# A change to a kernel

A Trainium2 kernel in raw Bass. Each change is traced through the code before it is run; then its result is given, and at the end why.

## The inputs

From the reference program:

~~~python
kernel_name = 'mk_prb_d1_jaxref_r4_58ec1c'
~~~

The reference program's inputs, by name, type and shape:

~~~text
L0_attn_inputs_q: float32 [16, 512, 256]
L0_attn_Wq: float32 [256, 256]
L0_attn_bq: float32 [256]
L0_attn_Wk: float32 [256, 256]
L0_attn_bk: float32 [256]
L0_attn_Wv: float32 [256, 256]
L0_attn_bv: float32 [256]
L0_attn_Wo: float32 [256, 256]
L0_attn_bo: float32 [256]
L0_ffn_w_in: float32 [1024, 256]
L0_ffn_w_out: float32 [256, 512]
L0_ffn_w1: float32 [1024, 256]
L0_ffn_w2: float32 [8, 256, 512]
L0_ffn_wg: float32 [2, 256]
L0_ffn_we: float32 [8, 256]
L0_ffn_gb: float32 [2]
L0_ffn_eb: float32 [8]
~~~

## The kernel

This version passes the check below. Parts that the changes do not touch are left out, as marked.

~~~python
import numpy as np
import concourse.bass as bass
from concourse import mybir
from contextlib import ExitStack
def layer_program(nc, x, w_k, w_v, w_q, w_o, w_in, w_out, w_exp, w_rt, b_q, b_kl, b_vo,
                  c_stay, c_round, out):
    f32, f32r, bf16, i32 = mybir.dt.float32, mybir.dt.float32r, mybir.dt.bfloat16, mybir.dt.int32
    ALU = mybir.AluOpType
    ACT = mybir.ActivationFunctionType
    AX = mybir.AxisListType.X
    P = 128
    B, S, D = 16, 512, 256
    N = B * S
    TB = S // P
    DC = D // P
    HC = 4
    E = 8
    NCLS = 12
    PAIRS = [(j, i) for j in range(4) for i in range(j + 1, 4)]
    NSLOT = 32
    TILES = (N + NCLS * (P - 1)) // P
    NH = (TILES + TB - 1) // TB
    NT = NH * TB
    GT = 2 * TB
    NG = (TILES + GT - 1) // GT
    LAST_TILES = TILES - (NG - 1) * GT
    CAP = N + P
    SENT = NCLS * CAP
    ROWS = SENT + P
    H1 = 512
    W1 = 2 * 1024
    UNIT = E * HC * D // B
    KS = 7
    EPS_LN, EPS_N = 1e-5, 1e-6
    h_d = nc.dram_tensor("h_d", (ROWS, H1), f32, kind="Internal").ap()
    tab_d = nc.dram_tensor("tab_d", (ROWS, 4), i32, kind="Internal").ap()
    ctx = ExitStack()
    with ctx:
        def sb(name, shape, dt):
            return ctx.enter_context(nc.sbuf_tensor(name, shape, dt))
        def sem(name):
            return ctx.enter_context(nc.semaphore(name))
        def pair(name, shape):
            return sb(name + "_hi", shape, f32r), sb(name + "_lo", shape, f32r)
        KL = D + 10
# ... lines 46 to 52 left out
        xt = sb("xt", [P, TB, D], f32)
        res = sb("res", [P, TB, D], f32)
        xn = xt
        xnT_hi, xnT_lo = pair("xnT", [P, DC, S])
# ... lines 57 to 59 left out
        phik = sb("phik", [P, TB, D], f32)
# ... lines 61 to 67 left out
        NROW = 16 + 4 * NSLOT
        stay = sb("stay", [P, 2 * P + DC * 32 + NROW + 11], f32)
        ident = stay[:, 0:P]
# ... lines 71 to 128 left out
        idx_cur = sb("idx_cur", [P, 2, TB], i32)
        hs = [phik[:, 0:2, :].rearrange("p t d -> p (t d)"), phik[:, 2:4, :].rearrange("p t d -> p (t d)"),
              expt[:, 0, :], expt[:, 1, :]]
        hb = [xt[:, 0:2, :].rearrange("p t d -> p (t d)"), xt[:, 2:4, :].rearrange("p t d -> p (t d)"),
              kb[:, 0:2, :].rearrange("p t d -> p (t d)"), kb[:, 2:4, :].rearrange("p t d -> p (t d)")]
        hT = [phiq[:, n, :].rearrange("p (j k) -> p j k", j=HC) for n in range(2)]
        rh_hi = [xnT_hi[:, n, :].rearrange("p (j k) -> p j k", j=HC) for n in range(2)] + [h_hi[:, n, :].rearrange("p (j k) -> p j k", j=HC) for n in range(2)]
# ... lines 136 to 148 left out
        bank = [ctx.enter_context(nc.psum_tensor(f"bank{i}", [P, 512], f32)) for i in range(8)]
# ... lines 150 to 169 left out
        t_done = sem("t_done")
# ... lines 171 to 173 left out
        hid_done = sem("hid_done")
        rh_done = sem("rh_done")
# ... lines 176 to 178 left out
        nb_done = sem("nb_done")
        m_done = sem("m_done")
        y_done = sem("y_done")
        info_done = sem("info_done")
        thi = sem("thi")
# ... lines 184 to 192 left out
        mhi_rdy = sem("mhi_rdy")
        kvT_rdy = sem("kvT_rdy")
        xn_rdy = sem("xn_rdy")
        tlo = sem("tlo")
        kb_rdy = sem("kb_rdy")
        phik_rdy = sem("phik_rdy")
        phiq_rdy = sem("phiq_rdy")
# ... lines 200 to 208 left out
        qn_rdy = sem("qn_rdy")
        qlo_rdy = sem("qlo_rdy")
        mlo_rdy = sem("mlo_rdy")
        base_rdy = sem("base_rdy")
# ... lines 213 to 221 left out
        res_rdy = sem("res_rdy")
        hlo_rdy = sem("hlo_rdy")
        row_st = sem("row_st")
        hs_st = sem("hs_st")
# ... lines 226 to 237 left out
        def wait(e, s, n):
            if not isinstance(n, int) or n > 0:
                e.wait_ge(s, n)
        def wait_apart(e, s, n):
            wait(e, s, n)
            if not isinstance(n, int):
                e.sem_inc(passed, 1)
        def rows_of(engine, first, n):
            return nc.values_load_multi_w_load_instructions(at_i[:, bass.ds(first, n)], [engine], min_val=0, max_val=SENT,
                                                            skip_runtime_bounds_check_because="tile_list sums one slot or none for each tile")[1]
        def first_row(b):
            return isinstance(b, int) and b == 0
        def rounds(e, body, n):
            body(0, False)
            with e.Fori(1, n - 1) as i:
                body(i, False)
            body(n - 1, True)
        def flat(buf):
            return buf[:, :, :].rearrange("p t n -> p (t n)")
        def by_chunk(cols, n):
            return cols.rearrange("p (c n) -> p c n", n=n)
# ... lines 259 to 272 left out
        def out_rows(b):
            return out[bass.ds(b * S, S), :].rearrange("(t p) d -> p t d", p=P)
        def x_rows(b):
            return x[bass.ds(b, 1), :, :].rearrange("o (t p) d -> p (o t) d", p=P)
        def mm3(e, to, w_hi, w_lo, m_hi_, m_lo_, first_, last_, free=False):
            e.matmul(to, w_hi, m_hi_, start=first_, stop=False, skip_group_check=free)
            e.matmul(to, w_hi, m_lo_, start=False, stop=False, skip_group_check=free)
            return e.matmul(to, w_lo, m_hi_, start=False, stop=last_, skip_group_check=free)
        def pieces(e, at, t, first):
            for i in range(first, first + 2):
                e.dma_start(hb[t][32 * i:32 * i + 32, :].rearrange("p (b f) -> p b f", b=TB),
                            h_d[bass.ds(at, P), i * P:(i + 1) * P].rearrange("(b p) f -> p b f", b=TB)).then_inc(h_ld[t], 16)
        @block.sync
        def _(sp):
            sp.dma_start(xt[:, :, :], x[0, :, :].rearrange("(t p) d -> p t d", p=P)).then_inc(x_ld, 16)
            def loads(done, pairs, stage):
                for to, of in [(buf, of) for buf, of, _, _ in stage] + pairs:
                    sp.dma_start(to, of).then_inc(done, 16)
# ... lines 291 to 298 left out
            sp.dma_start(tab_d[SENT:ROWS, :], fill[:, 0, :]).then_inc(fill_st, 16)
            def load(b, last):
                if not last:
                    sp.wait_ge(t_done, DC * (b + 1))
                    sp.dma_start(xt[:, :, :], x_rows(b + 1)).then_inc(x_ld, 16)
                if first_row(b):
                    sp.wait_ge(ffn_split, 1)
                else:
                    wait_apart(sp, base_rdy, DC * b)
                    sp.dma_start(out_rows(b - 1), res[:, :, :]).then_inc(base_st, 16)
                    wait_apart(sp, base_st, 16 * b)
                sp.dma_start(res[:, :, :], x_rows(b)).then_inc(r_ld, 16)
                if first_row(b):
                    sp.wait_ge(w1_split, 1)
                    loads(out_w_ld, [], stage_out)
                    sp.wait_ge(ffn_split, 3)
                else:
                    sp.wait_ge(wexp_split, b)
                sp.dma_start(wstage[:, 0:UNIT], w_exp[:, bass.ds(b * UNIT + W1, UNIT)]).then_inc(w_ld, 16)
            rounds(sp, load, B)
            sp.wait_ge(zero_set, 1)
            sp.wait_ge(ends_rdy, 1)
            for n in range(NCLS + 1):
# ... lines 322 to 332 left out
            sp.wait_ge(fill_st, 16 * (NCLS + 1))
            sp.wait_ge(row_st, 16 * TB * B)
            sp.wait_ge(hs_st, 16 * TB * B)
            sp.wait_ge(t_done, DC * B)
            def tiles_in(q):
                wait_apart(sp, tab_ld, 16 * TB * q)
                rows_at = rows_of(mybir.EngineType.SP, q * TB, TB)
                for t in range(TB):
                    at = rows_at[t]
                    if first_row(q) and t == 2:
                        sp.wait_ge(qlo_rdy, DC * B)
                    wait_apart(sp, tr_done, TB * q + t - 3)
                    pieces(sp, at, t, 0)
                    sp.dma_start(tab[:, bass.ds(q * TB + t, 1), :].rearrange("p t w -> p (t w)"),
                                 tab_d[bass.ds(at, P), :]).then_inc(tab_ld, 16)
            tiles_in(0)
            sp.wait_ge(base_rdy, DC * B)
            sp.dma_start(out_rows(B - 1), res[:, :, :]).then_inc(base_st, 16)
            with sp.Fori(1, NH) as q:
                tiles_in(q)
        @block.tensor
        def _(pe):
            def transposes(b):
                pe.wait_ge(xn_rdy, b + 1)
                for c in range(DC):
                    for t in range(TB):
                        mm = pe.transpose(bank[2 + 2 * c][:, t * P:(t + 1) * P], xn[:, t, c * P:(c + 1) * P], ident)
                    mm.then_inc(t_done, 1)
            w1_hi = wexp_hi[:, 0:W1].rearrange("p (c n) -> p c n", c=DC)
            w1_lo = wexp_lo[:, 0:W1].rearrange("p (c n) -> p c n", c=DC)
            def hidden(j, banks):
                for half in range(2):
                    lo = half * 512 + j * P
                    for c in range(DC):
                        mm = mm3(pe, bank[banks[half]][:, :], win_hi[:, c, lo:lo + P], win_lo[:, c, lo:lo + P],
                                 xnT_hi[:, c, :], xnT_lo[:, c, :], c == 0, c == DC - 1)
                mm.then_inc(hid_done, 1)
            def routed(t, banks):
                for half in range(2):
                    for c in range(DC):
                        mm = mm3(pe, bank[banks[half]][:, :], xnT_hi[:, c, t * P:(t + 1) * P], xnT_lo[:, c, t * P:(t + 1) * P],
                                 w1_hi[:, c, half * H1:(half + 1) * H1], w1_lo[:, c, half * H1:(half + 1) * H1], c == 0, c == DC - 1)
                mm.then_inc(rh_done, 1)
            def batch(b, last):
                for t in range(TB):
# ... lines 378 to 421 left out
                W = NSLOT
# ... lines 423 to 454 left out
                for c in range(DC):
                    mm = pe.matmul(bank[(6, 2)[c]][:, :], spread[:, c, :], qn_hi[:, 1, :], start=True, stop=True)
                    mm.then_inc(nb_done, 1)
                pe.wait_ge(rg_rdy, TB * b + 3)
                hidden(2, (3, 7))
                if last:
                    pe.wait_ge(info_rdy, 1)
                    pe.wait_ge(rank_rd, B)
                    for n in range(3):
                        mm = pe.matmul(bank[5][0:1, n * NT:(n + 1) * NT], info[0:NT, n:n + 1], ident[0:NT, 0:NT],
                                       start=True, stop=True)
                    mm.then_inc(info_done, 1)
                pe.wait_ge(rg_rdy, TB * (b + 1))
                hidden(3, (0, 1))
                pe.wait_ge(mlo_rdy, b + 1)
                pe.wait_ge(qn_rdy, DC * (b + 1))
                if not last:
                    transposes(b + 1)
                def y(t):
                    return bank[5 + t // 2][:, (t % 2) * D:(t % 2 + 1) * D]
                pe.wait_ge(rank_rd, b + 1)
# ... lines 476 to 479 left out
                for js in ((0, 1), (2,)):
                    pe.wait_ge(hlo_rdy, HC * b + js[-1] + 1)
                    for t in range(TB):
                        for j in js:
                            mm3(pe, y(t), h_hi[:, j, t * P:(t + 1) * P], h_lo[:, j, t * P:(t + 1) * P],
                                wout_hi[:, j, :], wout_lo[:, j, :], t % 2 == 0 and j == 0, False, True)
                pe.wait_ge(qlo_rdy, DC * (b + 1))
                pe.wait_ge(hlo_rdy, HC * (b + 1))
                for t in range(TB):
                    for c in range(DC):
# ... lines 490 to 493 left out
                    if t % 2 == 1:
                        mm.then_inc(y_done, 1)
            pe.wait_ge(kv_w_ld, 16 * 4)
            transposes(0)
            pe.wait_ge(w_split, 1)
            rounds(pe, batch, B)
            pe.wait_ge(wexp_split, B)
# ... lines 501 to 503 left out
            expert_regs = [nc.alloc_registers(f"expert{n}", [mybir.EngineType.PE]) for n in range(2 * GT)]
            def experts_in(q, half):
                nc.regs_load(expert_regs[2 * TB * half:2 * TB * (half + 1)],
                             experts_i[:, bass.ds(q * TB, TB), :].rearrange("p t n -> p (t n)"))
            def group(g, last):
                tiles = LAST_TILES if last else GT
                for t in range(tiles):
                    at = [nc.snap(r, [mybir.EngineType.PE], min_val=0, max_val=(E - 1) * HC * D)
                          for r in expert_regs[2 * t:2 * t + 2]]
                    wait(pe, ysum, GT * g + t - 7)
                    if first_row(g) and t in (5, 6):
                        pe.wait_ge(base_rdy, DC * B - 6 + t)
                    pe.wait_ge(tlo2, GT * g + t + 1)
                    for n in range(2):
# ... lines 518 to 522 left out
                        if n == 0 and t % TB == 0 and not last:
                            experts_in(2 * g + t // TB + 1, 1 - t // TB)
                    mm.then_inc(sw_done, 1)
            experts_in(0, 0)
            rounds(pe, group, NG)
        @block.scalar
        def _(act):
            def high_parts(stage):
                for buf, _, hi, _ in stage:
                    act.copy(hi, buf).then_inc(w_round, 1)
            def t_high(b):
                for c in range(DC):
                    act.wait_ge(t_done, DC * b + c + 1)
                    wait(act, hid_done, HC * b)
                    wait(act, rh_done, TB * b)
                    act.copy(xnT_hi[:, c, :], bank[2 + 2 * c][:, :]).then_inc(thi, 1)
            def silu(b, j, gate_bank):
                act.wait_ge(hid_done, HC * b + j + 1)
                wait(act, hlo_rdy, HC * b + j - 1)
                act.activation(gated[:, j % 2, :], bank[gate_bank][:, :], ACT.Silu).then_inc(sil_rdy, 1)
            def high(b, j):
                act.wait_ge(gate_rdy, HC * b + j + 1)
                act.copy(h_hi[:, j, :], gated[:, j % 2, :]).then_inc(hhi_rdy, 1)
            def routed_silu(b, t, gate_bank):
                act.wait_ge(rh_done, TB * b + t + 1)
                act.activation(hs[t], bank[gate_bank][:, :], ACT.Silu).then_inc(rsil_rdy, 1)
            def batch(b, last):
                if first_row(b):
                    act.wait_ge(w_split, 2)
                    act.wait_ge(const_set, 1)
                for i in range(2):
                    act.wait_ge(v_done, 2 * b + i + 1)
                    wait(act, acc_done, b)
                    act.copy(v[:, 2 * i:2 * i + 2, :, 0:P],
                             bank[7 if i == 0 else 0][:, :].rearrange("p (t c n) -> p t c n", t=2, c=DC)).then_inc(v_rdy, 1)
                    act.wait_ge(kb_rdy, TB * b + 2 * i + 2)
                    wait(act, hs_st, 16 * TB * b)
                    src = kb[:, 2 * i:2 * i + 2, :].rearrange("p t n -> p (t n)")
                    act.activation(expt[:, i, :], src, ACT.Relu, scale=-1.0).then_inc(neg_rdy, 1)
                    act.wait_ge(neg_rdy, 4 * b + i + 1)
                    act.activation(expt[:, i, :], expt[:, i, :], ACT.Exp, scale=-1.0).then_inc(ek_rdy, 1)
                act.wait_ge(lg_rdy, b + 1)
                act.activation(ex[:, :, :], lg[:, :, :], ACT.Exp).then_inc(ex_rdy, 1)
                for o in range(DC):
                    act.wait_ge(q_done, DC * b + o + 1)
                    act.wait_ge(phik_rdy, 2 * b + o + 1)
                    act.activation(expt[:, o, :], bank[4 + o][:, :], ACT.Relu, bias=nbq[:, o:o + 1], scale=-1.0).then_inc(neg_rdy, 1)
                    act.activation(relut[:, o, :], bank[4 + o][:, :], ACT.Relu, bias=bq[:, o:o + 1])
                    act.wait_ge(neg_rdy, 4 * b + o + 3)
                    act.activation(expt[:, o, :], expt[:, o, :], ACT.Exp, scale=-1.0).then_inc(eq_rdy, 1)
                wait(act, y_done, DC * b)
                if first_row(b):
                    act.wait_ge(w1_split, 2)
                silu(b, 0, 6)
                high(b, 0)
                silu(b, 1, 0)
                high(b, 1)
                act.wait_ge(acc_done, b + 1)
                act.wait_ge(phiq_rdy, DC * (b + 1))
                routed_silu(b, 0, 3)
                act.wait_ge(kvt_done, b + 1)
                act.copy(kvT[:, :, :].rearrange("p c n -> p (c n)"), bank[2][:, 0:DC * P]).then_inc(kvT_rdy, 1)
                routed_silu(b, 1, 0)
                routed_silu(b, 2, 3)
                act.wait_ge(m_done, b + 1)
                act.copy(m_hi[:, :, :].rearrange("p c n -> p (c n)"), bank[4][:, :]).then_inc(mhi_rdy, 1)
                routed_silu(b, 3, 0)
                for c in range(DC):
                    act.wait_ge(qn_rdy, DC * b + c + 1)
                    act.copy(qn_hi[:, c, :], qn[:, c, :]).then_inc(qhi_rdy, 1)
                silu(b, 2, 3)
                high(b, 2)
                silu(b, 3, 0)
                high(b, 3)
                if not last:
                    t_high(b + 1)
            act.wait_ge(kv_w_ld, 16 * 4)
            high_parts(stage_kv)
            act.wait_ge(q_w_ld, 16 * 4)
            high_parts(stage_q)
            t_high(0)
            act.wait_ge(in_w_ld, 16 * 2)
            high_parts(stage_in)
            act.wait_ge(w1_ld, 16 * 2)
            high_parts(stage_w1[:1])
            rounds(act, batch, B)
            def high_tile(t, g):
                act.wait_ge(tr_done, GT * g + t + 1)
                wait(act, sw_done, GT * g + t - 3)
                act.copy(rh_hi[t % TB], hT[t % 2]).then_inc(thi2, 1)
            def group(g, last):
                tiles = LAST_TILES if last else GT
                if not last:
                    rows_at = rows_of(mybir.EngineType.Activation, g * GT + TB, GT)
                for t in range(tiles):
                    if not first_row(g) or t > 0:
                        if first_row(g) and t == 2:
                            act.wait_ge(y_done, DC * B)
                        high_tile(t, g)
                    if not last:
                        pieces(act, rows_at[t], t % TB, 2)
            act.wait_ge(infoi_rdy, 1)
            act.wait_ge(zero_st, 16 * (NCLS + 1))
            act.wait_ge(hs_st, 16 * TB * B)
            act.wait_ge(t_done, DC * B)
            rows_at = rows_of(mybir.EngineType.Activation, 0, TB)
            for t in range(2):
                pieces(act, rows_at[t], t, 2)
            act.wait_ge(hid_done, HC * B)
            act.wait_ge(rh_done, TB * B)
            high_tile(0, 0)
            act.wait_ge(qlo_rdy, DC * B)
# ... lines 635 to 638 left out
        def _(dve):
            LN_LINKS, RT_LINKS = 2, 21
            PER = LN_LINKS + RT_LINKS
            state = [0, 0]
            def start(n):
                state[:] = n, 0
            def link(ins):
                ins.then_inc(v_link, 1)
                state[1] += 1
                dve.wait_ge(v_link, state[0] + state[1])
            def norm(b):
                dve.wait_ge(x_ld, 16 * (b + 1))
                for t in range(TB):
                    ins = dve.bn_stats(stats[:, t, :], xt[:, t, :])
                link(ins)
                if not isinstance(b, int):
                    dve.sem_inc(passed, 1)
                for t in range(TB):
                    ins = dve.bn_aggr(mv[:, t, :], stats[:, t, :])
                link(ins)
                dve.tensor_scalar(var[:, :], mv[:, :, 1], EPS_LN, None, ALU.add).then_inc(var_rdy, 1)
            def normalise(b):
                dve.wait_ge(rstd_rdy, b + 1)
                for t in range(TB):
                    ins = dve.tensor_scalar(xn[:, t, :], xt[:, t, :], mv[:, t, 0:1], rstd[:, t:t + 1], ALU.subtract, ALU.mult)
                ins.then_inc(xn_rdy, 1)
            def t_low(b):
                for c in range(DC):
                    dve.wait_ge(thi, DC * b + c + 1)
                    dve.tensor_tensor(xnT_lo[:, c, :], bank[2 + 2 * c][:, :], xnT_hi[:, c, :].bitcast(f32), ALU.subtract).then_inc(tlo, 1)
            def logits_in(b):
                dve.wait_ge(kb_rdy, TB * (b + 1))
                link(dve.tensor_tensor(lmax[:, :, 0], lg[:, :, 0], lg[:, :, 1], ALU.max))
                link(dve.tensor_reduce(lmax[:, :, 1:3], lg[:, :, 2:10].rearrange("p t (g e) -> p t g e", g=2), AX, ALU.max))
                dve.tensor_tensor(lg[:, :, 0:2], lg[:, :, 0:2], lmax[:, :, 0:1].broadcast_to([P, TB, 2]), ALU.subtract)
                l8 = lg[:, :, 2:10].rearrange("p t (g e) -> p t g e", g=2)
                dve.tensor_tensor(l8, l8, lmax[:, :, 1:3].unsqueeze(3).broadcast_to([P, TB, 2, 4]), ALU.subtract).then_inc(lg_rdy, 1)
            wj = w4[:, :, :].unsqueeze(3).broadcast_to([P, TB, 4, 4])
            wi = w4[:, :, :].unsqueeze(2).broadcast_to([P, TB, 4, 4])
# ... lines 678 to 705 left out
            def ranks_in(b):
                dve.wait_ge(rt_done, b + 1)
                dve.tensor_tensor(rank[:, :, :], rank_bank, run[:, :].unsqueeze(1).broadcast_to([P, TB + 1, NSLOT]),
                                  ALU.add).then_inc(rank_rd, 1)
            def table_rows(b):
                wait(dve, row_st, 16 * TB * b)
                wait(dve, hs_st, 16 * TB * b)
                dve.wait_ge(rank_rd, b + 1)
                wts = rows[:, :, :].bitcast(f32)
                q = cmq[:, :, :, :].rearrange("p t j i -> p t (j i)")
                dve.tensor_copy(run[:, :], rank[:, TB, :])
                link(dve.tensor_tensor(cmq[:, :, :, :], cmp[:, :, :, :], wj, ALU.mult))
                dve.tensor_tensor(rank[:, 0:TB, :], rank[:, 0:TB, :], oh[:, :, :], ALU.mult)
                link(dve.tensor_reduce(wts[:, :, 1], q, AX, ALU.add))
                dve.tensor_reduce(pos[:, :], rank[:, 0:TB, :], AX, ALU.add)
                link(dve.tensor_tensor(cmq[:, :, :, :], cmp[:, :, :, :], wi, ALU.mult))
                routed_gate(b, 0, 4)
                dve.tensor_copy(pos_i[:, :], pos[:, :])
                dve.tensor_copy(rows[:, :, 0], tok[:, :])
                link(dve.tensor_reduce(wts[:, :, 2], q, AX, ALU.add))
                dve.tensor_scalar(tok[:, :], tok[:, :], float(S), None, ALU.add).then_inc(row_rdy, 1)
            def gate(b, j, up_bank):
                dve.wait_ge(sil_rdy, HC * b + j + 1)
                dve.tensor_tensor(gated[:, j % 2, :], gated[:, j % 2, :], bank[up_bank][:, :], ALU.mult).then_inc(gate_rdy, 1)
            def routed_gate(b, t, up_bank):
                dve.wait_ge(rsil_rdy, TB * b + t + 1)
                dve.tensor_tensor(hs[t], hs[t], bank[up_bank][:, :], ALU.mult).then_inc(rg_rdy, 1)
            def batch(b, last):
                start(LN_LINKS + PER * b)
                def k_in(t):
                    dve.wait_ge(k_done, TB * b + t + 1)
                    dve.tensor_tensor(kb[:, t, :], bank[t][:, 0:D], bk, ALU.add)
                    dve.tensor_tensor(lg[:, t, :], bank[t][:, D:KL], brt, ALU.add).then_inc(kb_rdy, 1)
                def phi_k(i):
                    dve.wait_ge(ek_rdy, 2 * b + i + 1)
                    wait(dve, acc_done, b)
                    wait(dve, hs_st, 16 * TB * b)
                    dve.scalar_tensor_tensor(phik[:, 2 * i:2 * i + 2, :].rearrange("p t n -> p (t n)"),
                                             kb[:, 2 * i:2 * i + 2, :].rearrange("p t n -> p (t n)"), 0.0,
                                             expt[:, i, :], ALU.max, ALU.add).then_inc(phik_rdy, 1)
                for t in range(TB):
                    k_in(t)
                phi_k(0)
                logits_in(b)
                phi_k(1)
                probabilities(b)
                wait(dve, rt_done, b)
                best_two(b)
                if first_row(b):
                    dve.wait_ge(ffn_split, 2)
                for o in range(DC):
                    dve.wait_ge(eq_rdy, DC * b + o + 1)
                    wait(dve, nb_done, 3 * (b - 1) + 1)
                    dve.tensor_tensor(phiq[:, o, :], expt[:, o, :], relut[:, o, :], ALU.add).then_inc(phiq_rdy, 1)
                acc = bank[2][:, 0:DC * (P + 1)].rearrange("p (c n) -> p c n", c=DC)
# ... lines 761 to 780 left out
                    dve.wait_ge(rank_rd, B)
                    dve.tensor_copy(ends, rank[0:1, TB, :]).then_inc(ends_rdy, 1)
                table_rows(b)
                routed_gate(b, 1, 1)
                dve.wait_ge(nb_done, 3 * b + 1)
                dve.tensor_scalar(rn, bank[6][:, 0:P], EPS_N, None, ALU.max).then_inc(kstep, 1)
                dve.wait_ge(kstep, KS * b + 4)
# ... lines 788 to 794 left out
                                  own_block.unsqueeze(2).broadcast_to([P, TB, P]), ALU.mult).then_inc(rn_rdy, 1)
                if last:
                    tile_list()
                else:
                    norm(b + 1)
                routed_gate(b, 2, 7)
                dve.wait_ge(mhi_rdy, b + 1)
                mflat = "p c n -> p (c n)"
                dve.tensor_tensor(m_lo[:, :, :].rearrange(mflat), bank[4][:, :], m_hi[:, :, :].rearrange(mflat).bitcast(f32),
                                  ALU.subtract).then_inc(mlo_rdy, 1)
                routed_gate(b, 3, 1)
                for c in range(DC):
                    dve.wait_ge(nb_done, 3 * b + 2 + c)
                    dve.tensor_tensor(qn[:, c, :], phiq[:, c, :], bank[(6, 2)[c]][:, :], ALU.mult).then_inc(qn_rdy, 1)
                if not last:
                    normalise(b + 1)
                gate(b, 2, 7)
                for c in range(DC):
                    dve.wait_ge(qhi_rdy, DC * b + c + 1)
                    dve.tensor_tensor(qn_lo[:, c, :], qn[:, c, :], qn_hi[:, c, :].bitcast(f32), ALU.subtract).then_inc(qlo_rdy, 1)
                if last:
                    dve.wait_ge(info_done, 1)
                    dve.tensor_copy(experts_i.rearrange("p t n -> p n t"), bank[5][0:1, 0:2 * NT].rearrange("p (n t) -> p n t", n=2))
                    dve.tensor_copy(at_i, bank[5][0:1, 2 * NT:3 * NT]).then_inc(infoi_rdy, 1)
                gate(b, 3, 1)
                if not last:
                    t_low(b + 1)
                if last:
                    for t in range(2):
                        transposed(t, 0)
                    for t in range(2):
                        low(t, 0)
                dve.wait_ge(res_rdy, b + 1)
                for n in range(2):
                    dve.wait_ge(y_done, DC * b + n + 1)
                    two = res[:, 2 * n:2 * n + 2, :].rearrange("p t d -> p (t d)")
                    dve.tensor_tensor(two, two, bank[5 + n][:, :], ALU.add).then_inc(base_rdy, 1)
            def tile_list():
                dve.wait_ge(v_link, LN_LINKS + PER * (B - 1) + RT_LINKS)
                steps = [0]
                def step(ins):
                    ins.then_inc(t_link, 1)
                    steps[0] += 1
                    dve.wait_ge(t_link, steps[0])
                step(dve.scalar_tensor_tensor(cnt_i[:, :], run[:, :], float(P - 1), slot_row, ALU.add, ALU.subtract))
                step(dve.tensor_single_scalar(cnt_i[:, :], cnt_i[:, :], 7, ALU.arith_shift_right))
                dve.memset(sums[:, :, 0:NSLOT], 0.0)
                step(dve.tensor_copy(sums[:, 0, NSLOT:], cnt_i[:, :]))
                a, k = 0, 1
                while k < NSLOT:
                    step(dve.tensor_tensor(sums[:, 1 - a, NSLOT:], sums[:, a, NSLOT:],
                                           sums[:, a, NSLOT - k:2 * NSLOT - k], ALU.add))
                    a, k = 1 - a, 2 * k
                first, end = sums[:, a, NSLOT - 1:2 * NSLOT - 1], sums[:, a, NSLOT:]
                step(dve.tensor_scalar(memb[:, :], first, part, None, ALU.is_le))
                step(dve.scalar_tensor_tensor(memb[:, :], end, part, memb[:, :], ALU.is_gt, ALU.mult))
                dve.tensor_tensor(memt[:, 0, :], memb[:, :], slot_ea, ALU.mult)
                dve.tensor_tensor(memt[:, 1, :], memb[:, :], slot_eb, ALU.mult)
                step(dve.scalar_tensor_tensor(memt[:, 2, :], first, -float(P), slot_rel, ALU.mult, ALU.add))
                step(dve.scalar_tensor_tensor(memt[:, 2, :], memt[:, 2, :], part128, memb[:, :], ALU.add, ALU.mult))
                step(dve.tensor_reduce(info[:, 0:3], memt, AX, ALU.add))
                dve.tensor_scalar(info[:, 2:3], info[:, 2:3], float(SENT), None, ALU.add).then_inc(info_rdy, 1)
            def low_parts(stage, n):
                for buf, _, hi, lo in stage:
                    n += 1
                    dve.wait_ge(w_round, n)
                    ins = dve.tensor_tensor(lo, buf, hi.bitcast(f32), ALU.subtract)
                ins.then_inc(w_split, 1)
            def transposed(t, g):
                dve.wait_ge(h_ld[t % TB], 64 * (2 * g + t // TB + 1))
                wait(dve, tlo2, GT * g + t - 1)
                dve.transpose(hT[t % 2].rearrange("p j (b k) -> p b j k", b=TB),
                              hb[t % TB].rearrange("p (b j k) -> p b j k", b=TB, j=HC)).then_inc(tr_done, 1)
            def low(t, g):
                dve.wait_ge(thi2, GT * g + t + 1)
                dve.tensor_tensor(rh_lo[t % TB], hT[t % 2], rh_hi[t % TB].bitcast(f32), ALU.subtract).then_inc(tlo2, 1)
            dve.memset(triones[:, 1, :], 1.0)
            dve.memset(v[:, :, :, P:P + 1], 1.0)
            start(0)
            norm(0)
            normalise(0)
            low_parts(stage_kv, 0)
            t_low(0)
            low_parts(stage_q, len(stage_kv))
            dve.wait_ge(q_w_ld, 16 * 4)
            dve.wait_ge(kv_w_ld, 16 * 4)
# ... lines 881 to 888 left out
            def add(t, g, n):
                wts = cur[:, t // TB, t % TB, :].bitcast(f32)
                if n == 0:
                    dve.tensor_scalar(ring[t], bank[t][:, 0:D], wts[:, 1:2], None, ALU.mult).then_inc(ystep, 1)
                else:
                    dve.scalar_tensor_tensor(ring[t], bank[t][:, D:2 * D], wts[:, 2:3], ring[t],
                                             ALU.mult, ALU.add).then_inc(ysum, 1)
            def ahead(step, t, g, last):
                if not last or t < LAST_TILES:
                    if t < GT:
                        step(t, g)
                    else:
                        step(t - GT, g + 1)
            def group(g, last):
                tiles = LAST_TILES if last else GT
                for t in range(tiles):
                    wait(dve, out_st[t], 16 * g)
                    dve.wait_ge(cur_rdy, 2 * g + t // TB + 1)
                    dve.wait_ge(sw_done, GT * g + t + 1)
                    add(t, g, 0)
                    ahead(low, t + 3, g, last)
                    dve.wait_ge(ystep, GT * g + t + 1)
                    add(t, g, 1)
                    ahead(transposed, t + 4, g, last)
# ... lines 913 to 919 left out
        def _(pool):
# ... lines 921 to 925 left out
            def reciprocal_root(b):
                pool.wait_ge(var_rdy, b + 1)
                pool.tensor_tensor(rstd[:, :], var[:, :], mhalf[:, :], ALU.pow).then_inc(rstd_rdy, 1)
            def low(j, n, hhi, hlo):
                pool.wait_ge(hhi, n + 1)
                for half in range(2):
                    cols = slice(half * 256, half * 256 + 256)
                    ins = pool.tensor_tensor(h_lo[:, j, cols], gated[:, j % 2, cols], h_hi[:, j, cols].bitcast(f32), ALU.subtract)
                ins.then_inc(hlo, 1)
            def split(n, to, cols):
                wait_apart(pool, w_ld, 16 * (n + 1))
                half = cols // 2
                for k in range(2):
                    ins = pool.tensor_copy(wexp_hi[:, bass.ds(to + k * half, half)], wstage[:, k * half:(k + 1) * half])
                ins.then_inc(g_link, 1)
                pool.wait_ge(g_link, n + 1)
                for k in range(2):
                    ins = pool.tensor_tensor(wexp_lo[:, bass.ds(to + k * half, half)], wstage[:, k * half:(k + 1) * half],
                                             wexp_hi[:, bass.ds(to + k * half, half)].bitcast(f32), ALU.subtract)
                ins.then_inc(wexp_split, 1)
            def batch(b, last):
                def scatter(d, src, t, done):
                    pool.indirect_dma_start(d, bass.IndirectOffsetOnAxis(ap=pos_i[:, t:t + 1], axis=0), src, None).then_inc(done, 16)
                pool.wait_ge(r_ld, 16 * (b + 1))
                for t in range(TB):
                    ins = pool.tensor_tensor(res[:, t, :], res[:, t, :], bo, ALU.add)
                ins.then_inc(res_rdy, 1)
                split(b, b * UNIT + W1, UNIT)
                if last:
                    pool.wait_ge(wexp_split, B)
                    pool.memset(zeros, 0.0).then_inc(zero_set, 1)
                low(0, HC * b, hhi_rdy, hlo_rdy)
                low(1, HC * b + 1, hhi_rdy, hlo_rdy)
                if first_row(b):
                    pool.wait_ge(fill_st, 16 * (NCLS + 1))
                wait_apart(pool, row_rdy, b + 1)
                for t in range(TB):
                    scatter(tab_d, rows[:, t, :], t, row_st)
                if not last:
                    reciprocal_root(b + 1)
                for t in range(TB):
                    wait_apart(pool, rg_rdy, TB * b + t + 1)
                    scatter(h_d, hs[t], t, hs_st)
                low(2, HC * b + 2, hhi_rdy, hlo_rdy)
                low(3, HC * b + 3, hhi_rdy, hlo_rdy)
            reciprocal_root(0)
            def cut_in(of, n):
                return [of[:, k * 256:(k + 1) * 256] for k in range(n)]
            def low_part(buf, hi, lo, done):
                for b_, h_, l_ in zip(cut_in(buf, 4), cut_in(hi, 4), cut_in(lo, 4)):
                    ins = pool.tensor_tensor(l_, b_, h_.bitcast(f32), ALU.subtract)
                ins.then_inc(done, 1)
            def high_part(buf, hi):
                for b_, h_ in zip(cut_in(buf, 4), cut_in(hi, 4)):
                    ins = pool.tensor_copy(h_, b_)
                ins.then_inc(pool_set, 1)
# ... lines 982 to 996 left out
            def entries(g, half):
                wait_apart(pool, tab_ld, 16 * TB * (2 * g + half + 1))
                for t in range(TB):
                    wait_apart(pool, out_st[TB * half + t], 16 * g)
                pool.tensor_copy(cur[:, half, :, :], tab[:, bass.ds((2 * g + half) * TB, TB), :]).then_inc(cur_rdy, 1)
                wait_apart(pool, cur_rdy, 2 * g + half + 1)
                pool.tensor_copy(idx_cur[:, half, :], cur[:, half, :, 0]).then_inc(idxc_rdy, 1)
            def scatter(g, t):
                if t % TB == 0:
                    wait_apart(pool, idxc_rdy, 2 * g + t // TB + 1)
                wait_apart(pool, ysum, GT * g + t + 1)
                pool.indirect_dma_start(out, bass.IndirectOffsetOnAxis(ap=idx_cur[:, t // TB, t % TB:t % TB + 1], axis=0), ring[t], None,
                                        bounds_check=N - 1, oob_is_err=False, compute_op=ALU.add).then_inc(out_st[t], 16)
            def group(g, last):
                for t in range(LAST_TILES if last else GT):
                    scatter(g, t)
                    if not last and t == 1:
                        entries(g, 1)
                    if not last and t == 5:
                        entries(g + 1, 0)
# ... lines 1017 to 1021 left out
def constants():
    P, D, N = 128, 256, 8192
    p = np.arange(P)
    ident = np.eye(P, dtype=np.float32)
# ... lines 1026 to 1030 left out
    spread = np.ascontiguousarray(np.tile(heads.transpose(2, 1, 0), (4, 1, 1)))
# ... lines 1032 to 1044 left out
def kernel(**inputs):
    import concourse.bacc as bacc
    from concourse.bass_utils import run_bass_kernel_spmd
    a = {k: np.asarray(v) for k, v in inputs.items()}
    def chunks(w):
        k, n = w.shape
        return np.ascontiguousarray(w.reshape(k // 128, 128, n).transpose(1, 0, 2))
    def every(b):
        return np.ascontiguousarray(np.broadcast_to(b, (128, b.size)))
    w1 = a["L0_ffn_w1"].reshape(2, 4, 4, 32, 256).transpose(0, 2, 1, 3, 4).reshape(1024, 256)
    w1 = chunks(w1.T).reshape(128, -1)
    w2 = np.ascontiguousarray(a["L0_ffn_w2"].transpose(0, 2, 1).reshape(8, 4, 128, 256).transpose(2, 0, 1, 3)).reshape(128, -1)
    arrays = {
        "x": a["L0_attn_inputs_q"],
        "w_k": chunks(a["L0_attn_Wk"]),
        "w_v": chunks(a["L0_attn_Wv"]),
        "w_q": chunks(a["L0_attn_Wq"]),
        "w_o": chunks(a["L0_attn_Wo"]),
        "w_in": chunks(a["L0_ffn_w_in"].T),
        "w_out": chunks(a["L0_ffn_w_out"].T),
        "w_exp": np.concatenate([w1, w2], 1),
        "w_rt": chunks(np.concatenate([a["L0_ffn_wg"], a["L0_ffn_we"]], 0).T),
        "b_q": np.ascontiguousarray(a["L0_attn_bq"].reshape(2, 128).T),
        "b_kl": every(np.concatenate([a["L0_attn_bk"], a["L0_ffn_gb"], a["L0_ffn_eb"]])),
        "b_vo": every(np.concatenate([a["L0_attn_bv"], a["L0_attn_bo"]])),
# ... lines 1070 to 1073 left out
    args = [nc.dram_tensor(k, v.shape, mybir.dt.from_np(v.dtype), kind="ExternalInput").ap() for k, v in arrays.items()]
    args.append(nc.dram_tensor("out", (8192, 256), mybir.dt.float32, kind="ExternalOutput").ap())
# ... lines 1076 to 1079 left out
~~~

## The check

Each version is built for the chip and then run in the instruction-level simulator with its race detector on. The run must end, and the outputs must be finite and agree with the reference within bounds. A version can fail by a data race, a semaphore race, a deadlock, NaN or inf, wrong values, a read of memory that it has not written, or a refusal by the build. The simulator fills memory that was never written with NaN and refuses most reads of bytes that still belong to an earlier tile.

## Change 1, to the kernel above

~~~diff
--- before.py
+++ after.py
@@ -34,6 +34,7 @@
     EPS_LN, EPS_N = 1e-5, 1e-6
     h_d = nc.dram_tensor("h_d", (ROWS, H1), f32, kind="Internal").ap()
     tab_d = nc.dram_tensor("tab_d", (ROWS, 4), i32, kind="Internal").ap()
+    xn_d = nc.dram_tensor("xn_d", (S, D), f32, kind="Internal").ap()
     ctx = ExitStack()
     with ctx:
         def sb(name, shape, dt):
@@ -129,6 +130,8 @@
         idx_cur = sb("idx_cur", [P, 2, TB], i32)
         hs = [phik[:, 0:2, :].rearrange("p t d -> p (t d)"), phik[:, 2:4, :].rearrange("p t d -> p (t d)"),
               expt[:, 0, :], expt[:, 1, :]]
+        xn_blocks = xt[:, :, :].rearrange("p t d -> p (t d)").rearrange("p (b c k) -> p b c k", c=DC, k=32)
+        xT = phik[:, :, :].rearrange("p t d -> p (t d)").rearrange("p (c s) -> p c s", c=DC)
         hb = [xt[:, 0:2, :].rearrange("p t d -> p (t d)"), xt[:, 2:4, :].rearrange("p t d -> p (t d)"),
               kb[:, 0:2, :].rearrange("p t d -> p (t d)"), kb[:, 2:4, :].rearrange("p t d -> p (t d)")]
         hT = [phiq[:, n, :].rearrange("p (j k) -> p j k", j=HC) for n in range(2)]
@@ -193,6 +196,9 @@
         mhi_rdy = sem("mhi_rdy")
         kvT_rdy = sem("kvT_rdy")
         xn_rdy = sem("xn_rdy")
+        xn_st = sem("xn_st")
+        xn_ld = sem("xn_ld")
+        xT_rdy = sem("xT_rdy")
         tlo = sem("tlo")
         kb_rdy = sem("kb_rdy")
         phik_rdy = sem("phik_rdy")
@@ -299,7 +305,10 @@
             sp.dma_start(tab_d[SENT:ROWS, :], fill[:, 0, :]).then_inc(fill_st, 16)
             def load(b, last):
                 if not last:
-                    sp.wait_ge(t_done, DC * (b + 1))
+                    if first_row(b):
+                        sp.wait_ge(t_done, DC)
+                    else:
+                        wait_apart(sp, xT_rdy, 2 * b)
                     sp.dma_start(xt[:, :, :], x_rows(b + 1)).then_inc(x_ld, 16)
                 if first_row(b):
                     sp.wait_ge(ffn_split, 1)
@@ -315,6 +324,13 @@
                 else:
                     sp.wait_ge(wexp_split, b)
                 sp.dma_start(wstage[:, 0:UNIT], w_exp[:, bass.ds(b * UNIT + W1, UNIT)]).then_inc(w_ld, 16)
+                if not last:
+                    wait_apart(sp, xn_rdy, b + 2)
+                    sp.dma_start(xn_d.rearrange("(t p) d -> p t d", p=P), xn[:, :, :]).then_inc(xn_st, 16)
+                    wait_apart(sp, xn_st, 16 * (b + 1))
+                    for i in range(4):
+                        sp.dma_start(xt[32 * i:32 * i + 32, :, :].rearrange("p t d -> p (t d)").rearrange("p (b f) -> p b f", f=D // 4),
+                                     xn_d[:, i * (D // 4):(i + 1) * (D // 4)].rearrange("(b p) f -> p b f", p=32)).then_inc(xn_ld, 16)
             rounds(sp, load, B)
             sp.wait_ge(zero_set, 1)
             sp.wait_ge(ends_rdy, 1)
@@ -333,7 +349,7 @@
             sp.wait_ge(fill_st, 16 * (NCLS + 1))
             sp.wait_ge(row_st, 16 * TB * B)
             sp.wait_ge(hs_st, 16 * TB * B)
-            sp.wait_ge(t_done, DC * B)
+            sp.wait_ge(xT_rdy, 2 * (B - 1))
             def tiles_in(q):
                 wait_apart(sp, tab_ld, 16 * TB * q)
                 rows_at = rows_of(mybir.EngineType.SP, q * TB, TB)
@@ -352,11 +368,13 @@
                 tiles_in(q)
         @block.tensor
         def _(pe):
-            def transposes(b):
-                pe.wait_ge(xn_rdy, b + 1)
+            def first_transposes():
+                pe.wait_ge(xn_rdy, 1)
                 for c in range(DC):
                     for t in range(TB):
-                        mm = pe.transpose(bank[2 + 2 * c][:, t * P:(t + 1) * P], xn[:, t, c * P:(c + 1) * P], ident)
+                        for i in range(4):
+                            at = i * (D // 4) + c * 32
+                            mm = pe.matmul(bank[2 + 2 * c][32 * i:32 * i + 32, t * P:(t + 1) * P], xn[:, t, at:at + 32], ident, start=True, stop=True)
                     mm.then_inc(t_done, 1)
             w1_hi = wexp_hi[:, 0:W1].rearrange("p (c n) -> p c n", c=DC)
             w1_lo = wexp_lo[:, 0:W1].rearrange("p (c n) -> p c n", c=DC)
@@ -466,10 +484,7 @@
                     mm.then_inc(info_done, 1)
                 pe.wait_ge(rg_rdy, TB * (b + 1))
                 hidden(3, (0, 1))
-                pe.wait_ge(mlo_rdy, b + 1)
                 pe.wait_ge(qn_rdy, DC * (b + 1))
-                if not last:
-                    transposes(b + 1)
                 def y(t):
                     return bank[5 + t // 2][:, (t % 2) * D:(t % 2 + 1) * D]
                 pe.wait_ge(rank_rd, b + 1)
@@ -483,6 +498,7 @@
                         for j in js:
                             mm3(pe, y(t), h_hi[:, j, t * P:(t + 1) * P], h_lo[:, j, t * P:(t + 1) * P],
                                 wout_hi[:, j, :], wout_lo[:, j, :], t % 2 == 0 and j == 0, False, True)
+                pe.wait_ge(mlo_rdy, b + 1)
                 pe.wait_ge(qlo_rdy, DC * (b + 1))
                 pe.wait_ge(hlo_rdy, HC * (b + 1))
                 for t in range(TB):
@@ -494,7 +510,7 @@
                     if t % 2 == 1:
                         mm.then_inc(y_done, 1)
             pe.wait_ge(kv_w_ld, 16 * 4)
-            transposes(0)
+            first_transposes()
             pe.wait_ge(w_split, 1)
             rounds(pe, batch, B)
             pe.wait_ge(wexp_split, B)
@@ -530,12 +546,16 @@
             def high_parts(stage):
                 for buf, _, hi, _ in stage:
                     act.copy(hi, buf).then_inc(w_round, 1)
+            def first_high():
+                for c in range(DC):
+                    act.wait_ge(t_done, c + 1)
+                    act.copy(xnT_hi[:, c, :], bank[2 + 2 * c][:, :]).then_inc(thi, 1)
             def t_high(b):
-                for c in range(DC):
-                    act.wait_ge(t_done, DC * b + c + 1)
-                    wait(act, hid_done, HC * b)
-                    wait(act, rh_done, TB * b)
-                    act.copy(xnT_hi[:, c, :], bank[2 + 2 * c][:, :]).then_inc(thi, 1)
+                act.wait_ge(xT_rdy, 2 * b)
+                act.wait_ge(hid_done, HC * b)
+                act.wait_ge(rh_done, TB * b)
+                for c in range(DC):
+                    act.copy(xnT_hi[:, c, :], xT[:, c, :]).then_inc(thi, 1)
             def silu(b, j, gate_bank):
                 act.wait_ge(hid_done, HC * b + j + 1)
                 wait(act, hlo_rdy, HC * b + j - 1)
@@ -600,7 +620,7 @@
             high_parts(stage_kv)
             act.wait_ge(q_w_ld, 16 * 4)
             high_parts(stage_q)
-            t_high(0)
+            first_high()
             act.wait_ge(in_w_ld, 16 * 2)
             high_parts(stage_in)
             act.wait_ge(w1_ld, 16 * 2)
@@ -624,7 +644,7 @@
             act.wait_ge(infoi_rdy, 1)
             act.wait_ge(zero_st, 16 * (NCLS + 1))
             act.wait_ge(hs_st, 16 * TB * B)
-            act.wait_ge(t_done, DC * B)
+            act.wait_ge(xT_rdy, 2 * (B - 1))
             rows_at = rows_of(mybir.EngineType.Activation, 0, TB)
             for t in range(2):
                 pieces(act, rows_at[t], t, 2)
@@ -662,10 +682,26 @@
                 for t in range(TB):
                     ins = dve.tensor_scalar(xn[:, t, :], xt[:, t, :], mv[:, t, 0:1], rstd[:, t:t + 1], ALU.subtract, ALU.mult)
                 ins.then_inc(xn_rdy, 1)
+            def first_low():
+                for c in range(DC):
+                    dve.wait_ge(thi, c + 1)
+                    dve.tensor_tensor(xnT_lo[:, c, :], bank[2 + 2 * c][:, :], xnT_hi[:, c, :].bitcast(f32), ALU.subtract).then_inc(tlo, 1)
+            def x_transposed(b, half):
+                if half == 0:
+                    dve.wait_ge(xn_ld, 64 * b)
+                    dve.wait_ge(hs_st, 16 * TB * b)
+                dve.transpose(xT[:, :, half * 256:half * 256 + 256].rearrange("p c (b k) -> p b c k", k=32),
+                              xn_blocks[:, 8 * half:8 * half + 8, :, :]).then_inc(xT_rdy, 1)
             def t_low(b):
                 for c in range(DC):
                     dve.wait_ge(thi, DC * b + c + 1)
-                    dve.tensor_tensor(xnT_lo[:, c, :], bank[2 + 2 * c][:, :], xnT_hi[:, c, :].bitcast(f32), ALU.subtract).then_inc(tlo, 1)
+                    dve.tensor_tensor(xnT_lo[:, c, :], xT[:, c, :], xnT_hi[:, c, :].bitcast(f32), ALU.subtract).then_inc(tlo, 1)
+            def base(b):
+                dve.wait_ge(res_rdy, b + 1)
+                for n in range(2):
+                    dve.wait_ge(y_done, DC * b + n + 1)
+                    two = res[:, 2 * n:2 * n + 2, :].rearrange("p t d -> p (t d)")
+                    dve.tensor_tensor(two, two, bank[5 + n][:, :], ALU.add).then_inc(base_rdy, 1)
             def logits_in(b):
                 dve.wait_ge(kb_rdy, TB * (b + 1))
                 link(dve.tensor_tensor(lmax[:, :, 0], lg[:, :, 0], lg[:, :, 1], ALU.max))
@@ -743,8 +779,14 @@
                     dve.scalar_tensor_tensor(phik[:, 2 * i:2 * i + 2, :].rearrange("p t n -> p (t n)"),
                                              kb[:, 2 * i:2 * i + 2, :].rearrange("p t n -> p (t n)"), 0.0,
                                              expt[:, i, :], ALU.max, ALU.add).then_inc(phik_rdy, 1)
+                if not first_row(b):
+                    if not last:
+                        norm(b + 1)
+                    base(b - 1)
                 for t in range(TB):
                     k_in(t)
+                    if t == 1 and not first_row(b) and not last:
+                        normalise(b + 1)
                 phi_k(0)
                 logits_in(b)
                 phi_k(1)
@@ -781,6 +823,8 @@
                     dve.wait_ge(rank_rd, B)
                     dve.tensor_copy(ends, rank[0:1, TB, :]).then_inc(ends_rdy, 1)
                 table_rows(b)
+                if first_row(b):
+                    norm(1)
                 routed_gate(b, 1, 1)
                 dve.wait_ge(nb_done, 3 * b + 1)
                 dve.tensor_scalar(rn, bank[6][:, 0:P], EPS_N, None, ALU.max).then_inc(kstep, 1)
@@ -795,8 +839,8 @@
                                   own_block.unsqueeze(2).broadcast_to([P, TB, P]), ALU.mult).then_inc(rn_rdy, 1)
                 if last:
                     tile_list()
-                else:
-                    norm(b + 1)
+                if first_row(b):
+                    normalise(1)
                 routed_gate(b, 2, 7)
                 dve.wait_ge(mhi_rdy, b + 1)
                 mflat = "p c n -> p (c n)"
@@ -806,8 +850,6 @@
                 for c in range(DC):
                     dve.wait_ge(nb_done, 3 * b + 2 + c)
                     dve.tensor_tensor(qn[:, c, :], phiq[:, c, :], bank[(6, 2)[c]][:, :], ALU.mult).then_inc(qn_rdy, 1)
-                if not last:
-                    normalise(b + 1)
                 gate(b, 2, 7)
                 for c in range(DC):
                     dve.wait_ge(qhi_rdy, DC * b + c + 1)
@@ -816,19 +858,18 @@
                     dve.wait_ge(info_done, 1)
                     dve.tensor_copy(experts_i.rearrange("p t n -> p n t"), bank[5][0:1, 0:2 * NT].rearrange("p (n t) -> p n t", n=2))
                     dve.tensor_copy(at_i, bank[5][0:1, 2 * NT:3 * NT]).then_inc(infoi_rdy, 1)
+                if not last:
+                    x_transposed(b + 1, 0)
                 gate(b, 3, 1)
                 if not last:
+                    x_transposed(b + 1, 1)
                     t_low(b + 1)
                 if last:
                     for t in range(2):
                         transposed(t, 0)
                     for t in range(2):
                         low(t, 0)
-                dve.wait_ge(res_rdy, b + 1)
-                for n in range(2):
-                    dve.wait_ge(y_done, DC * b + n + 1)
-                    two = res[:, 2 * n:2 * n + 2, :].rearrange("p t d -> p (t d)")
-                    dve.tensor_tensor(two, two, bank[5 + n][:, :], ALU.add).then_inc(base_rdy, 1)
+                    base(b)
             def tile_list():
                 dve.wait_ge(v_link, LN_LINKS + PER * (B - 1) + RT_LINKS)
                 steps = [0]
@@ -874,7 +915,7 @@
             norm(0)
             normalise(0)
             low_parts(stage_kv, 0)
-            t_low(0)
+            first_low()
             low_parts(stage_q, len(stage_kv))
             dve.wait_ge(q_w_ld, 16 * 4)
             dve.wait_ge(kv_w_ld, 16 * 4)
@@ -946,6 +987,8 @@
             def batch(b, last):
                 def scatter(d, src, t, done):
                     pool.indirect_dma_start(d, bass.IndirectOffsetOnAxis(ap=pos_i[:, t:t + 1], axis=0), src, None).then_inc(done, 16)
+                if not first_row(b) and not last:
+                    reciprocal_root(b + 1)
                 pool.wait_ge(r_ld, 16 * (b + 1))
                 for t in range(TB):
                     ins = pool.tensor_tensor(res[:, t, :], res[:, t, :], bo, ALU.add)
@@ -961,8 +1004,8 @@
                 wait_apart(pool, row_rdy, b + 1)
                 for t in range(TB):
                     scatter(tab_d, rows[:, t, :], t, row_st)
-                if not last:
-                    reciprocal_root(b + 1)
+                if first_row(b):
+                    reciprocal_root(1)
                 for t in range(TB):
                     wait_apart(pool, rg_rdy, TB * b + t + 1)
                     scatter(h_d, hs[t], t, hs_st)
@@ -1049,21 +1092,23 @@
     def chunks(w):
         k, n = w.shape
         return np.ascontiguousarray(w.reshape(k // 128, 128, n).transpose(1, 0, 2))
+    def blocks(w):
+        return np.ascontiguousarray(w.reshape(4, 2, 32, -1).transpose(0, 2, 1, 3).reshape(128, 2, -1))
     def every(b):
         return np.ascontiguousarray(np.broadcast_to(b, (128, b.size)))
     w1 = a["L0_ffn_w1"].reshape(2, 4, 4, 32, 256).transpose(0, 2, 1, 3, 4).reshape(1024, 256)
-    w1 = chunks(w1.T).reshape(128, -1)
+    w1 = blocks(w1.T).reshape(128, -1)
     w2 = np.ascontiguousarray(a["L0_ffn_w2"].transpose(0, 2, 1).reshape(8, 4, 128, 256).transpose(2, 0, 1, 3)).reshape(128, -1)
     arrays = {
         "x": a["L0_attn_inputs_q"],
-        "w_k": chunks(a["L0_attn_Wk"]),
-        "w_v": chunks(a["L0_attn_Wv"]),
-        "w_q": chunks(a["L0_attn_Wq"]),
+        "w_k": blocks(a["L0_attn_Wk"]),
+        "w_v": blocks(a["L0_attn_Wv"]),
+        "w_q": blocks(a["L0_attn_Wq"]),
         "w_o": chunks(a["L0_attn_Wo"]),
-        "w_in": chunks(a["L0_ffn_w_in"].T),
+        "w_in": blocks(a["L0_ffn_w_in"].T),
         "w_out": chunks(a["L0_ffn_w_out"].T),
         "w_exp": np.concatenate([w1, w2], 1),
-        "w_rt": chunks(np.concatenate([a["L0_ffn_wg"], a["L0_ffn_we"]], 0).T),
+        "w_rt": blocks(np.concatenate([a["L0_ffn_wg"], a["L0_ffn_we"]], 0).T),
         "b_q": np.ascontiguousarray(a["L0_attn_bq"].reshape(2, 128).T),
         "b_kl": every(np.concatenate([a["L0_attn_bk"], a["L0_ffn_gb"], a["L0_ffn_eb"]])),
         "b_vo": every(np.concatenate([a["L0_attn_bv"], a["L0_attn_bo"]])),
~~~

### Trace

1. Diff by hunk.
 - DRAM `xn_d` [512, 256] f32 is added, with views `xn_blocks` of `xt` and `xT` of `phik`.
 - Semaphores `xn_st`, `xn_ld` and `xT_rdy` are added.
 - SP: the x load for b >= 1 waits on `xT_rdy`. A store of `xn` to `xn_d` and four blocked loads back into `xt` are added. The tail waits for `xT_rdy` 30.
 - PE: `transposes` becomes `first_transposes`, 32-column matmuls into banks 2 and 4, used once. The `mlo_rdy` wait moves later.
 - ACT: `first_high` reads PSUM, `t_high` reads `xT`; the tail waits for `xT_rdy` 30.
 - DVE: `first_low`, `x_transposed` and `base` are added. `norm` and `normalise` move, and `base(b-1)` runs in batch b.
 - Pool: `reciprocal_root` moves to the start of batches 1..14; batch 0 keeps its place.
 - Host: `blocks` replaces `chunks` for weights contracted with xn.

2. Feature layout. Load i puts `xn[32b+p, 64i+f]` at partition 32i+p, block b, column f, with 16 blocks of 64 = 1024 columns. `xn_blocks` splits f into 32c+k. The 32x32 transpose gives `xT[32i+k, c, 32b+p] = xn[32b+p, 64i+32c+k]`. Half 0 covers b = 0..7, columns 0..255; half 1 covers the rest. Host `blocks` maps row 64i+32c+k to [32i+k, c]. These agree for K, V, Q, router, `w_in` and `w1`. `w_o`, `w_out` and `w2` do not contract xn and keep `chunks` or their own layout.

3. First batch. `at = i * (D // 4) + c * 32`, and the output sits on partitions 32i..32i+31, so feature 64i+32c+m lands at partition 32i+m of chunk c: the same layout. Is the operand legal? Output starts are 0, 32, 64 and 96, which the Trainium skill's TensorE page lists as column tiles; K is 128, N is 128, and xn and ident are f32. Each matmul has `start=True, stop=True`. A clear touches only written-bits of its own quadrant, not data, so earlier t columns survive. The increment on the last matmul stands for all, since that page states matmuls complete in program order.

4. Is the DVE transpose legal? Input is [128, 8, 2, 32] and output is "p c (b k) -> p b c k", both f32 in SBUF, 512 elements each side. Whole 32x32 blocks match what the skill gives for VectorE transpose.

5. `xt` lifetime, first trips. x(1) loads after `t_done` 2, so PE has read xn(0). DVE `norm(1)` waits `x_ld` 32; `normalise(1)` raises `xn_rdy` to 2; SP waits 2, stores, waits `xn_st` 16, then overwrites `xt`. DVE waits `xn_ld` 64 before transposing. SP then waits `xT_rdy` 2 before x(2). Middle trip b=7: x(8) after `xT_rdy` 14; `xn_rdy` 9; `xn_st` 128; the transpose of 8 waits `xn_ld` 512. Last trip b=14: x(15), `xn_ld` 960, `xT_rdy` 30. `load(15)` touches neither. Tail loads into `hb[0]` and `hb[1]` wait for 30, so this buffer is closed.

6. `xn_d` reuse: can the store for batch b+1 overtake the loads for batch b? `xn_rdy` b+2 comes from `normalise(b+1)`, later on DVE than `dve.wait_ge(xn_ld, 64 * b)` in `x_transposed(b, 0)`. The loads have completed, so the order holds.

7. `phik` as `xT`. Its first half is `hs[0]` and its second `hs[1]`, which Pool scatters. `dve.wait_ge(hs_st, 16 * TB * b)`, called with b+1, demands all scatters of the batch; at b=0 that is 64 = 4 x 16. Half 1 follows on the same queue. Is the read in `t_low` a same-engine read-after-write without a wait? It waits on `thi`, which ACT raises after `xT_rdy` 2b, so both transposes have completed. The next `phi_k` write follows those `thi` waits and `t_low` on DVE. ACT has therefore finished reading too.

8. `xnT_hi` and `xnT_lo` overwrites: `t_high` waits `hid_done` 4b and `rh_done` 4b before either copy, and `t_low` follows `thi`. The matmuls printed after `hidden(3)` read `h_hi` and `wout`, not xnT.

9. Statistics. `stats`, `mv`, `var`, `rstd` now move earlier. In batch b >= 1 `norm(b+1)` raises `var_rdy` to b+2; Pool's first act in the batch waits for it and gives `rstd_rdy` b+2, which `normalise(b+1)` awaits after `k_in(1)`. A next `norm` comes after that normalise, and its `link` after `bn_stats` waits on `v_link`, which covers normalise's reads of `mv`, before `bn_aggr` overwrites it; no statistic is overwritten early. In batch 0 `norm(1)` follows `table_rows`, and Pool's `reciprocal_root(1)` follows the table scatter that needs `row_rdy` 1, already raised.

10. `v_link` counts: batch 0 has 21 + 2, batches 1..14 have 2 + 21, and batch 15 has 21. `start(LN_LINKS + PER * b)` still equals the total before each batch; `tile_list` still waits 2 + 345 + 21 = 368. The sequence inside a batch may change, because `link` counts as issued.

11. PSUM banks after the delayed `base`. Before: `t_low(b)`, `base(b-1)`, `k_in(b)`. Now: `t_low(b)`, `norm(b+1)`, `base(b-1)`, `k_in(b)`. Q uses bank 5 and hidden(0) bank 6; the PE waits before them are in left-out `batch` lines. A wait on `kb_rdy` of batch b still covers `base(b-1)`, and a wait on `base_rdy` covers the adds that it counts; only norm's events moved ahead, and of those `var_rdy` goes to Pool and `v_link` to DVE itself. For bank 4, `mlo_rdy` is still awaited before the batch ends, before Q of the next batch. Bank 6 keeps the `qn_rdy` wait before y. No conflict shows.

12. Deadlock question in batch b. DVE waits `x_ld` for x(b+1): SP needs only `xT_rdy` 2b, from the previous batch. `base(b-1)` needs `y_done`, whose inputs (`hlo_rdy`, `qlo_rdy`, `mlo_rdy`) precede it. SP then gets `base_rdy` 2b, stores, loads res, passes `wexp_split` b from Pool's previous batch, and gets `xn_rdy`. Pool's `r_ld` wait follows its reciprocal root. `x_transposed(b+1, 0)` before `gate(b, 3, 1)` needs scatters that follow `rg_rdy`, raised earlier by routed gate 3, and Pool issues them before `low(2)`. No cycle. In batch 0 SP passes `ffn_split` 3 before the xn store; Pool's `split(0)` needed the load after that wait anyway, ahead of `reciprocal_root(1)`.

13. Final batch: `base(14)` runs at its start and `base(15)` at its end, giving `base_rdy` 32 = DC * B. SP's last store waits on that.

14. Weighing. No printed line gives a fault. The riskiest access is `xT` written over `hs[0]` and `hs[1]` while scatters may be reading, closed by `dve.wait_ge(hs_st, 16 * TB * b)`; next is the delayed bank 5 and 6 read, whose PE waits are partly unprinted. The forecast is that the version passes.

Verdict before the run: it passes the check (chance of passing: 83 in 100).

### Result

The version passed the check. It also gave the right result on a Trainium2 chip.

## Why change 1 passed

A near version failed with a data race:

~~~text
PsumBankConflict: PSUM bank conflict (core 0): PE WRITE(bank6) and the earlier DVE READ(bank6) both use PSUM bank 6, partitions 0-31, and nothing orders them: the earlier instruction is DVE instruction #104 and engine PE is only synchronized with DVE instructions through #103.
Prior Instruction I-4139 : DVE TensorTensor wait:S[nb_done]>=2 out=[dt.float32@kb_set:[[1024, 128], [1, 512]]] in=[dt.float32@phiq_set:[[1024, 128], [1, 512]], dt.float32@bank6_set:[[512, 128], [1, 512]]] op=AluOpType.mult  update:S[qn_rdy]++1
[cut]
~~~

From that version to this one:

~~~diff
--- before.py
+++ after.py
@@ -485,4 +485,5 @@
                 pe.wait_ge(rg_rdy, TB * (b + 1))
                 hidden(3, (0, 1))
+                pe.wait_ge(qn_rdy, DC * (b + 1))
                 def y(t):
                     return bank[5 + t // 2][:, (t % 2) * D:(t % 2 + 1) * D]
~~~

The break that the near version shows is on PSUM bank 6 at the end of a batch. DVE computes `qn` with c = 0 from `bank[(6, 2)[c]]`, which is bank 6. PE soon writes y(2) and y(3) into `bank[5 + t // 2]`, also bank 6. Change 1 removes `transposes(b + 1)` and moves the `mlo_rdy` wait below the first y matmuls. It keeps `pe.wait_ge(qn_rdy, DC * (b + 1))` above them. In batch 0 that wait is for 2, so both reads, of banks 6 and 2, have finished.

The near version lacks exactly that line. Its message names DVE TensorTensor I-4139, with `nb_done` >= 2 = 3*0 + 2 + 0, reading bank 6 and incrementing `qn_rdy`: batch 0, c = 0. PE was synchronized only through DVE #103, likely `routed_gate(b, 3, 1)`, whose `rg_rdy` PE awaits before `hidden(3, (0, 1))`. The PE write is likely y(2). The `hlo_rdy` wait for js (0, 1) needs only the gates of j = 0 and 1, issued before that read. The `mlo_rdy` wait, even in its old place, would not help: DVE issues the instruction that raises `mlo_rdy` before both `qn` operations.

The rule, from the message and the Trainium skill's PSUM page: a TensorE write and a VectorE read of one bank and quadrant must be ordered. The near version on a chip: not run.

The trace in hindsight. Step 11 holds the deciding fact: "Bank 6 keeps the `qn_rdy` wait before y". It is brief: it does not name the DVE `qn` read that the line orders, and step 14 ranks `phik` reuse first, with the `base` read of banks 5 and 6 next.

Step 11 also rests partly on left-out PE waits for Q and `hidden(0)` against the later `base(b-1)`. The pass settles that doubt for the simulator's check; the right result on a chip is separate evidence for that run. Recounted: 2 + 23*15 + 21 = 368 links, `xT_rdy` 30, `xn_ld` 960 and `base_rdy` 32 all hold.

To carry over. When a change removes PE work that sat behind a wait, list every PSUM bank that later matmuls write, and keep the wait that orders them after the other engine's last read of that bank: here `qn_rdy` for bank 6.
